# A change to a kernel

A Trainium2 kernel in raw Bass. Each change is traced through the code before it is run; then its result is given, and at the end why.

## The inputs

The reference program's inputs, by name, type and shape:

~~~text
x: float32 [16, 64, 256]
ctx_2048: float32 [16, 64, 256]
mask_BxS2_bk0: bool [16, 64]
g_xattn: float32 [2]
g_ffn: float32 [2]
L0_xattn_w: float32 [256]
L0_xattn_u: float32 [256]
L0_ffn_w_gate_up: float32 [2048, 256]
L0_ffn_w_proj: float32 [256, 1024]
L1_ffn_weight: float32 [256, 256]
L1_ffn_weight_scale: float32 []
L1_ffn_bias: float32 [256]
~~~

## The kernel

This version passes the check below. Parts that the changes do not touch are left out, as marked.

~~~python
from contextlib import ExitStack
import concourse.bass as bass
from concourse import mybir
from concourse.alu_op_type import AluOpType as ALU
ACT = mybir.ActivationFunctionType
AX_X = mybir.AxisListType.X
F32 = mybir.dt.float32
BF16 = mybir.dt.bfloat16
FP16 = mybir.dt.float16
U16 = mybir.dt.uint16
U32 = mybir.dt.uint32
U8 = mybir.dt.uint8
P = 128
LN_EPS = 1e-5
RMS_EPS = 2.0 ** -23
GROUP = 64
SCALE_MIN = 1e-8
WARM_FIRST = 9
WARM_SECOND = 3
WARM_THIRD = 8
WARM_FFN = 10
WARM_LAST = 6
WARM_BETWEEN = 3
BONUS_CAP = 60.0
# ... lines 25 to 28 left out
MASKED = 1e30
def gated_blocks(nc, x, ctx_in, mask, g_xattn, g_ffn, w_decay, u_bonus, w_gate_up, w_proj,
                 w_lin, w_lin_scale, b_lin, out):
    B, T, C = x.shape
    H = w_proj.shape[1]
    NTOK = B * T
    TILES = NTOK // P
    CHUNKS = 2
    TPC = TILES // CHUNKS
    CT = TPC * P
    BPC = B // CHUNKS
    CH = C // P
    HT = H // P
    RG = 4
    PAIRS = 6
    PARTS = [(0, TPC, 2), (TPC, 2, 7), (TPC + 2, 2, 6)]
    PART_UNITS = [(0, HT), (HT, HT // 2), (HT + HT // 2, HT // 2)]
    UNITS = 2 * HT
    XT_COUNT = (CH, CH + 1, CH + 2)
    XT_BANK = (3, 7)
    MIX_BANK = (2, 3, 7)
    MSQ_BANK = (2, 7, 4)
    GU_PAIRS = 4
    assert (C, T, H, CT) == (256, 64, 1024, 512)
    with ExitStack() as ctx:
        def sb(name, shape, dt=F32):
            return ctx.enter_context(nc.sbuf_tensor(name, shape, dt))
        def sem(name):
            return ctx.enter_context(nc.semaphore(name))
        ps = ctx.enter_context(nc.psum_tensor("ps", [P, 8, 512], F32))
        wgu_b = nc.dram_tensor("wgu_b", (2 * H, C), BF16)
        wp_b = nc.dram_tensor("wp_b", (C, H), BF16)
# ... lines 61 to 64 left out
        wgu_raw = sb("wgu_raw", [P, RG, 4, C])
        wp_raw = sb("wp_raw", [P, 2, H])
        wlin_raw = sb("wlin_raw", [P, 2, C])
        wT = sb("wT", [P, PAIRS, 1024], BF16)
# ... lines 69 to 72 left out
        ident = sb("ident", [P, P])
# ... lines 74 to 76 left out
        ones_col = sb("ones_col", [P, 1])
# ... lines 78 to 87 left out
        masked_bias = sb("masked_bias", [P, 1])
# ... lines 89 to 127 left out
        E = sb("E", [P, TILES, P])
# ... lines 129 to 143 left out
        ET = wp_raw[:, 0, :]
# ... lines 145 to 151 left out
        res = xs
        in_x = [sem(f"in_x{i}") for i in range(3)]
        in_ctx = [sem("in_ctx0"), sem("in_ctx1")]
        wgu_cast = [sem(f"wgu_cast{i}") for i in range(RG)]
        wp_cast = sem("wp_cast")
        in_wT = [sem(f"in_wT{i}") for i in range(PAIRS)]
        in_wlin = sem("in_wlin")
        in_w = sem("in_w")
# ... lines 160 to 172 left out
        edges_ready = sem("edges_ready")
# ... lines 174 to 183 left out
        G_ready = sem("G_ready")
# ... lines 185 to 201 left out
        wsc_raw = sem("wsc_raw")
# ... lines 203 to 249 left out
        x_t = x.rearrange("b t c -> (b t) c").rearrange("(i p) c -> p i c", p=P)
        ctx_t = ctx_in.rearrange("b t c -> (b t) c").rearrange("(i p) c -> p i c", p=P)
        out_t = out.rearrange("b t c -> (b t) c").rearrange("(i p) c -> p i c", p=P)
        wgu_rows = w_gate_up.rearrange("(g r) c -> g r c", g=RG)
        wgu_b_rows = wgu_b.rearrange("(g r) c -> g r c", g=RG)
        wlin_t = w_lin.rearrange("(o p) i -> p o i", p=P)
        mask_t = mask.rearrange("(a i two) m -> a i two m", a=1, two=2)
        ROW_GROUPS = [0, 2, 1, 3]
        QUANT_ORDER = (0, 1, 4, 2, 3, 5)
        def gu_bank(n, up):
            return 4 + 2 * (n % 2) + up if n < HT else 4 + (2 * (n - HT) + up) % 3
        def part_of(n):
            return 0 if n < HT else 1 + (n - HT) // (HT // 2)
        def added(n):
            return n - HT - part_of(n) + 1
        def tiles_of(q):
            return slice(PARTS[q][0], PARTS[q][0] + PARTS[q][1])
        def cols_of(q):
            return slice(PARTS[q][0] * P, (PARTS[q][0] + PARTS[q][1]) * P)
        def by_half(a):
            return a.rearrange("p (c t) -> p c t", c=CH)
        def xqt_block(k):
            return by_half(xqt[:, k, :])
        def xqm_block(k):
            return by_half(xqm[:, k, :])
        def xq_block(k):
            return xq[:, :, 2 * k * P:2 * (k + 1) * P]
        block = ctx.enter_context(nc.Block())
        @block.sync
        def _(sp):
            for q in range(2):
                sp.dma_start(xs[:, 2 * q:2 * q + 2, :], x_t[:, 2 * q:2 * q + 2, :]).then_inc(in_x[q], 16)
            sp.dma_start(ctx_sb[:, 0:TPC, :], ctx_t[:, 0:TPC, :]).then_inc(in_ctx[0], 16)
            sp.dma_start(xs[:, TPC:TILES, :], x_t[:, TPC:TILES, :]).then_inc(in_x[2], 16)
            sp.dma_start(ctx_sb[:, TPC:TILES, :], ctx_t[:, TPC:TILES, :]).then_inc(in_ctx[1], 16)
            for p in range(GU_PAIRS):
                g = ROW_GROUPS[p]
                sp.wait_ge(wgu_cast[g], 16)
                for a in range(CH):
                    sp.dma_start(wT[:, p, a * 512:(a + 1) * 512], wgu_b[g * 512:(g + 1) * 512, a * P:(a + 1) * P],
                                 transpose=True).then_inc(in_wT[p], 16)
            sp.wait_ge(wp_cast, 16)
            for ht in range(HT):
                p, o = GU_PAIRS + ht // 4, (ht % 4) * C
                sp.dma_start(wT[:, p, o:o + C], wp_b[:, ht * P:(ht + 1) * P], transpose=True).then_inc(in_wT[p], 16)
            sp.dma_start(wlin_raw[:, :, :], wlin_t).then_inc(in_wlin, 16)
            for k in range(4):
                sp.wait_ge(fin_ready, k + 1)
                sp.dma_start(out_t[:, 2 * k:2 * k + 2, :], res[:, 2 * k:2 * k + 2, :]).then_inc(out_done, 16)
            sp.wait_ge(out_done, 64)
        @block.gpsimd
        def _(pool):
            own = [0]
            def link(ins):
                own[0] += 1
                ins.then_inc(own_p, 1)
                pool.wait_ge(own_p, own[0])
            pool.memset(ident[:, :], 0.0).then_inc(ident_0, 1)
            pool.wait_ge(ident_0, 1)
            pool.affine_select(out=ident[:, :], in_=ident[:, :], compare_op=ALU.not_equal, fill=1.0, base=0,
# ... lines 310 to 312 left out
                      allow_small_or_imprecise_dtypes=True)
            pool.memset(ones_row_b[:, :], 1.0)
            pool.memset(ones_row[:, :], 1.0).then_inc(const_ready, 1)
            def cast_weights(g):
                pool.dma_start(wgu_b_rows[g], wgu_rows[g]).then_inc(wgu_cast[g], 16)
            cast_weights(ROW_GROUPS[0])
            cast_weights(ROW_GROUPS[1])
            pool.memset(kv.rearrange("p k w b t -> p (k w b) t")[:, :, 0:1], 0.0).then_inc(edges_ready, 1)
            def power_and_shift(stage, first, n, count):
                tiles = slice(first, first + n)
                pool.wait_ge(mv_ready[stage], count)
                link(pool.tensor_scalar(ve[:, stage, tiles], mv[:, stage, tiles, 1], LN_EPS, 1.0, ALU.add, ALU.mult))
                link(pool.tensor_tensor(rstd[:, stage, tiles], ve[:, stage, tiles], minus_half[:, 0:n], ALU.pow))
                link(pool.tensor_scalar(nmean[:, tiles], mv[:, stage, tiles, 0], -1.0, 0.0, ALU.mult, ALU.add))
                pool.tensor_tensor(shift[:, tiles], nmean[:, tiles], rstd[:, stage, tiles],
                                   ALU.mult).then_inc(rstd_ready[stage], 1)
            def power(stage, first, n, count):
                tiles = slice(first, first + n)
                pool.wait_ge(mv_ready[stage], count)
                link(pool.tensor_scalar(ve[:, stage, tiles], mv[:, stage, tiles, 1], LN_EPS, 1.0, ALU.add, ALU.mult))
                pool.tensor_tensor(rstd[:, stage, tiles], ve[:, stage, tiles], minus_half[:, 0:n],
                                   ALU.pow).then_inc(rstd_ready[stage], 1)
            def add_bias(k, q):
                pool.wait_ge(xn_ready[3], q + 1)
                pool.tensor_tensor(res[:, 2 * k:2 * k + 2, :], res[:, 2 * k:2 * k + 2, :],
                                   bias_bc[:, :].unsqueeze(1).broadcast_to([P, 2, C]), ALU.add).then_inc(resb_ready, 1)
            power(0, 0, TPC, 1)
            pool.memset(dec[:, :, :], 1.0).then_inc(dec_0, 1)
            pool.wait_ge(dec_0, 1)
            pool.memset(dec.rearrange("p c (b t) -> p c b t", t=T + 1)[:, :, :, 0:1], 0.0).then_inc(dec_0, 1)
            pool.wait_ge(dec_0, 2)
            pool.wait_ge(decay_exp, 1)
            for c in range(CH):
                pool.tensor_scalar(dec[:, c, :], dec[:, c, :], decay[:, c:c + 1], 0.0, ALU.mult,
                                   ALU.add).then_inc(dec_ready, 1)
            pool.memset(masked_bias[:, :], -MASKED).then_inc(edges_ready, 1)
            for g in ROW_GROUPS[2:]:
                cast_weights(g)
            pool.dma_start(wp_b[:, :], w_proj).then_inc(wp_cast, 16)
            power_and_shift(0, TPC, TPC, 2)
            pool.memset(ones_col[:, :], 1.0)
            pool.memset(E[:, :, :], 0.0).then_inc(edges_ready, 1)
            power_and_shift(1, 0, TPC, 1)
            pool.wait_ge(tg_ready, 1)
            pool.tensor_tensor(wls_tg[:, :], wls[:, :], tg[:, 3:4], ALU.mult).then_inc(wls_ready, 1)
# ... lines 358 to 368 left out
            def rms_power(q):
                pool.wait_ge(msq_ready, q + 1)
                pool.tensor_tensor(rinv[:, tiles_of(q)], msq[:, tiles_of(q)], minus_half[:, 0:PARTS[q][1]],
                                   ALU.pow).then_inc(rinv_ready, 1)
            def part_power(stage, q):
                power(stage, PARTS[q][0], PARTS[q][1], q + 1)
# ... lines 375 to 395 left out
        def _(act):
# ... lines 397 to 405 left out
            act.activation(mb_row.rearrange("a i s m -> a (i s m)"), m_row.rearrange("a i s m -> a (i s m)"),
                           ACT.Copy).then_inc(mask_row, 1)
            act.wait_ge(cols_ps, 1)
            act.activation(wls[:, :], wls_col, ACT.Copy)
            act.activation(tg[:, :], gate_cols, ACT.Tanh).then_inc(tg_ready, 1)
            def front_value(h, c):
                act.wait_ge(vT_ready, CH * h + c + 1)
                act.activation(ctxT[:, c, h * CT:(h + 1) * CT], ps[:, 2 + c, :], ACT.Copy).then_inc(ctxT_ready, 1)
            def front_key(k):
                act.wait_ge(kT_ready, k + 1)
                act.activation(kv[:, k, 0, :, 1:T + 1], ps[:, k % CH, :].rearrange("p (b t) -> p b t", t=T),
                               ACT.Exp).then_inc(G_ready, 1)
            def invert(k):
                act.wait_ge(den_ready, k + 1)
                act.activation(den[:, k, :], den[:, k, :], ACT.Ln).then_inc(ln_den, 1)
                act.wait_ge(ln_den, k + 1)
                act.activation(den[:, k, :], den[:, k, :], ACT.Exp, scale=-1.0).then_inc(inv_ready, 1)
            def ln_apply(stage, first, n, count):
                act.wait_ge(rstd_ready[stage], count)
                for i in range(first, first + n):
                    ins = act.activation(xn[:, i, :], res[:, i, :], ACT.Identity, scale=rstd[:, stage, i:i + 1],
                                         bias=shift[:, i:i + 1])
                ins.then_inc(xn_ready_act, 1)
            def scales_in(p):
                act.wait_ge(wsum_ps, p + 1)
                bank = 4 + 2 * (p % 2)
                act.activation(wscale[:, p, :], ps[:, bank:bank + 2, :].rearrange("p a b -> p (a b)"), ACT.Copy,
                               scale=1.0 / GROUP).then_inc(wsc_raw, 1)
            def xn_high(g):
                act.wait_ge(xnT_ps, g + 1)
                if g < CH:
                    act.activation(xhi[:, 0, g, :], ps[:, 2 + g, :], ACT.Copy).then_inc(xhi_ready, 1)
                else:
                    o = (g - CH) * 2 * P
                    act.activation(xhi[:, 1, :, o:o + 2 * P], by_half(ps[:, XT_BANK[g - CH], :]), ACT.Copy).then_inc(xhi_ready, 1)
            def mask_in():
                act.wait_ge(edges_ready, 2)
                act.wait_ge(mask_ps_ready, 1)
                act.activation(mask_add.rearrange("p i m -> p (i m)"), mask_ps, ACT.Identity, scale=MASKED,
                               bias=masked_bias[:, 0:1]).then_inc(mask_ready, 1)
            front_value(0, 0)
            act.wait_ge(cols_ready, 2)
            act.activation(exp_out[:, :], exp_in[:, :], ACT.Exp).then_inc(decay_exp, 1)
            act.wait_ge(edges_ready, 1)
            front_key(0)
            front_value(0, 1)
            front_key(1)
            act.preload_act_table_set("natural_log_exp_and_others")
            mask_in()
            front_value(1, 0)
            front_value(1, 1)
            invert(0)
            scales_in(0)
            scales_in(1)
            invert(1)
            scales_in(2)
            ln_apply(0, TPC, TPC, 2)
            front_key(CH)
            ln_apply(1, 0, TPC, 1)
            front_key(CH + 1)
            scales_in(3)
            xn_high(0)
            xn_high(1)
            scales_in(4)
            act.preload_act_table_set("silu_and_others")
            scales_in(5)
            def silu(n):
                act.wait_ge(gate_ps, n + 1)
                if n >= 2:
                    act.wait_ge(h_ready, n - 1)
                act.activation(sil[:, n % 2, :], ps[:, gu_bank(n, 0), :], ACT.Silu).then_inc(sil_ready, 1)
            def square(n):
                act.wait_ge(h_ready, n + 1)
                if 4 <= n < HT + 3:
                    act.wait_ge(sq_used, n - 3)
                elif n == HT + 3:
                    act.wait_ge(msq_ps, 1)
                elif n >= HT + 4:
                    act.wait_ge(sqsum_ready, added(HT + 3))
                act.activation(squares[n % 4], hidden[n // HT][:, n % HT, :], ACT.Square).then_inc(sq_ready, 1)
            def project_weight(a):
                act.wait_ge(wq_ready, QUANT_ORDER.index(GU_PAIRS + a) + 1)
                act.activation(wpf[:, a, :], wT[:, GU_PAIRS + a, :], ACT.Copy).then_inc(wpf_ready, 1)
            def linear_weight():
                act.wait_ge(wlT_ps, 1)
                act.wait_ge(wls_ready, 1)
                act.activation(wl[:, :, :].rearrange("p c o -> p (c o)"), ps[:, 3, :], ACT.Copy, scale=wls_tg[:, 0:1])
                act.activation(wl_parts[:, 0, :, :].rearrange("p c o -> p (c o)"), ps[:, 3, :], ACT.Copy,
                               scale=wls_tg[:, 0:1]).then_inc(wl_f, 1)
            def bias_spread():
                act.wait_ge(bias_ps, 1)
                act.activation(bias_bc[:, :], ps[:, 0, 0:C], ACT.Copy).then_inc(bias_in, 1)
            def linear_middle():
                act.wait_ge(wl_rest, 1)
                act.activation(wl_parts[:, 1, :, :], wl_res[:, 0, :, :], ACT.Copy).then_inc(wl_mid, 1)
            def q_in(q):
                first, n, bank = PARTS[q]
                if q == 0:
                    for c in range(CH):
                        act.wait_ge(qT_ps, c + 1)
                        act.activation(qT[:, c, cols_of(q)], ps[:, bank + c, :], ACT.Copy).then_inc(qT_ready, 1)
                else:
                    act.wait_ge(qT_ps, XT_COUNT[q])
                    act.activation(qT[:, :, cols_of(q)], by_half(ps[:, bank, :]), ACT.Copy).then_inc(qT_ready, 1)
            def softmax_exp(q):
                act.wait_ge(scs_ready, q + 1)
                for s in range(2):
                    r = slice(64 * s, 64 * s + 64)
                    act.activation(E[r, tiles_of(q), 64 * s:64 * s + 64], scs[r, tiles_of(q), :], ACT.Exp).then_inc(E_ready, 1)
            def attn_in(q):
                first, n, bank = PARTS[q]
                act.wait_ge(ET_ps, q + 1)
                act.activation(ET[:, cols_of(q)], ps[:, bank + (q == 0), 0:n * P], ACT.Copy).then_inc(ET_ready, 1)
            def xn3_in(q):
                first, n, bank = PARTS[q]
                if q == 0:
                    for c in range(CH):
                        act.wait_ge(xn3T_ps, c + 1)
                        act.activation(xn3T[:, c, cols_of(q)], ps[:, bank + c, :], ACT.Copy).then_inc(xn3T_ready, 1)
                else:
                    act.wait_ge(xn3T_ps, XT_COUNT[q])
                    act.activation(xn3T[:, :, cols_of(q)], by_half(ps[:, bank, :]), ACT.Copy).then_inc(xn3T_ready, 1)
            for n in range(UNITS):
                silu(n)
                if n >= 1 and n not in (HT, HT + 4):
                    square(n - 1)
                if n == 1:
                    bias_spread()
                    linear_weight()
                if n == 2:
                    project_weight(0)
                if n == 5:
                    project_weight(1)
                if n in (3, 5):
                    act.preload_act_table_set("natural_log_exp_and_others")
# ... lines 541 to 573 left out
            for k in range(4):
                act.wait_ge(lin_ps, k + 1)
                act.activation(res[:, 2 * k:2 * k + 2, :].rearrange("p i c -> p (i c)"), ps[:, k, :], ACT.Copy).then_inc(fin_ready, 1)
        @block.tensor
        def _(pe):
            def spread_rows():
                pe.wait_ge(in_w, 16)
                pe.wait_ge(in_rows, 64)
                for c in range(CH):
                    pe.matmul(ps[:, 6, 2 * c:2 * c + 2], wu_rows[0:2, c * P:(c + 1) * P], ident[0:2, 0:2], start=True, stop=True)
                pe.matmul(ps[:, 1, 4:9], ones_row[0:1, :], g_row[0:1, 0:5], start=True, stop=True).then_inc(cols_ps, 1)
            def spread_mask():
                pe.wait_ge(mask_row, 1)
                for half in range(2):
                    mm = pe.matmul(ps[64 * half:64 * half + 64, 7, :], ones_row_b[0:1, :], mb_row[0:1, :, half, :],
                                   start=True, stop=True)
                mm.then_inc(mask_ps_ready, 1)
            def front_values(h):
                pe.wait_ge(in_ctx[h], 16)
                for c in range(CH):
                    if h > 0:
                        pe.wait_ge(ctxT_ready, CH * (h - 1) + c + 1)
                    for i in range(TPC):
                        t = pe.transpose(ps[:, 2 + c, i * P:(i + 1) * P],
                                         ctx_sb[:, h * TPC + i, c * P:(c + 1) * P], ident[:, :])
                    t.then_inc(vT_ready, 1)
            def decay_row(h, c):
                if h == 0:
                    if c == 0:
                        pe.wait_ge(const_ready, 1)
                        pe.wait_ge(guard_row, 1)
                    if c == 1:
                        pe.wait_ge(tg_ready, 1)
                else:
                    pe.wait_ge(G_ready, CH * (h - 1) + c + 1)
                pe.matmul(ps[:, c, :], ngrow[0:1, c * P:(c + 1) * P], t_row[0:1, :],
                          start=True, stop=False, skip_group_check=True)
            def front_keys(h, c):
                if h == 0:
                    pe.wait_ge(xn_ready[0], 1)
                else:
                    pe.wait_ge(xn_ready_act, 1)
                for i in range(TPC):
                    mm = pe.matmul(ps[:, c, i * P:(i + 1) * P], xn[:, h * TPC + i, c * P:(c + 1) * P], ident[:, :],
                                   start=False, stop=(i == TPC - 1), skip_group_check=True)
                mm.then_inc(kT_ready, 1)
            def weight_sums(p):
                pe.wait_ge(wabs_ready, p + 1)
                bank = 4 + 2 * (p % 2)
                if p == 1:
                    pe.wait_ge(mask_ready, 1)
                    pe.wait_ge(cols_ready, 2)
                if p >= 2:
                    pe.wait_ge(wsc_raw, p - 1)
                for a in range(2):
                    mm = pe.matmul(ps[:, bank + a, :], group_ones[:, :], wabs[:, p, a * 512:(a + 1) * 512],
                                   start=True, stop=True)
                mm.then_inc(wsum_ps, 1)
            def spread_greatest():
                pe.wait_ge(amax_ready, 1)
                pe.transpose(ps[:, 4, 0:P], amax1[:, :].broadcast_to([P, P]), ident[:, :]).then_inc(aspread_ps, 1)
            def y_back(q):
                first, n, _ = PARTS[q]
                bank = MIX_BANK[q]
                if q == 0:
                    pe.wait_ge(y_ready, CH)
                    pe.wait_ge(ctxT_ready, CHUNKS * CH)
                elif q == 1:
                    pe.wait_ge(y_ready, 2 * CH)
                    pe.wait_ge(wl_f, 1)
                else:
                    pe.wait_ge(h_ready, HT)
                k = CH * (first // TPC)
                for i in range(n):
                    for c in range(CH):
                        o = (i % 2) * C + c * P
                        col = (first + i) % TPC * P
                        t = pe.transpose(ps[:, bank + i // 2, o:o + P], y[:, k + c, col:col + P], ident[:, :])
                    if i % 2:
                        t.then_inc(yT_ready, 1)
            def first_half_xT():
                pe.wait_ge(res_ready[1], 1)
                pe.wait_ge(xn_ready_act, 2)
                for c in range(CH):
                    for i in range(TPC):
                        t = pe.transpose(ps[:, 2 + c, i * P:(i + 1) * P], xn[:, i, c * P:(c + 1) * P], ident[:, :])
                    t.then_inc(xnT_ps, 1)
            def second_half_xT(g):
                pe.wait_ge(res_ready[1], 2 + g)
                pe.wait_ge(xn_ready[1], 1 + g)
                for c in range(CH):
                    for i in range(2):
                        o = c * 2 * P + i * P
                        t = pe.transpose(ps[:, XT_BANK[g], o:o + P], xn[:, TPC + 2 * g + i, c * P:(c + 1) * P], ident[:, :])
                t.then_inc(xnT_ps, 1)
# ... lines 669 to 691 left out
            def gate_up(n):
                j = n % HT
                if n < HT:
                    pe.wait_ge(wq_ready, 2 if j < 4 else 5)
                if n == 0:
                    pe.wait_ge(xlo_ready, CH)
                if n < 2:
                    pe.wait_ge(wsc_raw, PAIRS - 1 + n)
                if n >= HT and n == PART_UNITS[part_of(n)][0]:
                    pe.wait_ge(xlo_ready, CH + part_of(n))
                for up in range(2):
                    bank = gu_bank(n, up)
                    if n >= HT:
                        if up:
                            pe.wait_ge(sil_ready, n)
                        else:
                            pe.wait_ge(h_ready, n - 1)
                    elif n >= 2:
                        if up:
                            pe.wait_ge(h_ready, n - 1)
                        else:
                            pe.wait_ge(sil_ready, n - 1)
                    if n < HT:
                        blocks = [(j, 0, slice(0, CT), 0)]
                    else:
                        o = (part_of(n) - 1) * 2 * P
                        m = 2 * ((n - HT) % (HT // 2))
                        blocks = [(m, 0, slice(o, o + 2 * P), 1), (m + 1, 2 * P, slice(o, o + 2 * P), 1)]
                    for jj, d, cols, h in blocks:
                        p = 2 * (jj // 4) + up
                        out = ps[:, bank, d:d + cols.stop - cols.start]
                        for c in range(CH):
                            w = wT[:, p, c * 512 + (jj % 4) * P:c * 512 + (jj % 4 + 1) * P]
                            pe.matmul(out, w, xhi[:, h, c, cols], start=(c == 0), stop=False)
                            mm = pe.matmul(out, w, xlo[:, h, c, cols], start=False, stop=(c == CH - 1))
                    mm.then_inc(up_ps if up else gate_ps, 1)
            def project(n, halves=(0, 1)):
                q, j = part_of(n), n % HT
                if n == 0:
                    pe.wait_ge(bias_in, 1)
                if n == HT:
                    pe.wait_ge(res_ready[2], 1)
                pe.wait_ge(h_ready, n + 1)
                if q == 0:
                    pe.wait_ge(wpf_ready, 1 + j // 4)
                    for i in range(TPC):
                        o = (i % 2) * C
                        mm = pe.matmul(ps[:, i // 2, o:o + C], h0[:, j, i * P:(i + 1) * P],
                                       wpf[:, j // 4, (j % 4) * C:(j % 4 + 1) * C],
                                       start=(j == 0 and i % 2 == 0), stop=(j == HT - 1), skip_group_check=True)
                else:
                    m = 2 * ((n - HT) % (HT // 2))
                    for e in halves:
                        for i in range(2):
                            o = e * 2 * P + i * P
                            mm = pe.matmul(ps[:, q - 1, i * C:(i + 1) * C], h1[:, j, o:o + P],
                                           wpf[:, (m + e) // 4, ((m + e) % 4) * C:((m + e) % 4 + 1) * C],
                                           start=(m + e == 0 and i == 0), stop=(m + e == HT - 1), skip_group_check=True)
                if n + 1 == sum(PART_UNITS[q]) and halves[-1] == 1:
                    mm.then_inc(proj_ps, 1)
            def unit_squares(n):
                pe.wait_ge(sq_ready, n + 1)
                if n == 0:
                    pe.wait_ge(xlo_ready, CH)
                    pe.wait_ge(edges_ready, 3)
                for i in range(TPC):
                    mm = pe.matmul(ps[:, MSQ_BANK[0], i:i + 1], squares[n % 4][:, i * P:(i + 1) * P], ones_col[:, :],
                                   start=(n == 0 and i == 0), stop=(n == HT - 1), skip_group_check=True)
                if n == HT - 1:
                    mm.then_inc(msq_ps, 1)
                else:
                    mm.then_inc(sq_used, 1)
# ... lines 764 to 771 left out
            def sums_second():
                pe.wait_ge(sqsum_ready, added(HT + 3))
                square_sums(1, sqsum[:, 0, :], True, True)
            def sums_third():
                pe.wait_ge(h_ready, UNITS)
                pe.wait_ge(sqsum_ready, added(UNITS - 2))
                square_sums(2, sqsum[:, 1, :], True, False)
                pe.wait_ge(sq_ready, UNITS)
                square_sums(2, squares[(UNITS - 1) % 4], False, True)
# ... lines 781 to 799 left out
            def attend(q):
# ... lines 801 to 807 left out
                mm.then_inc(att_ps, 1)
            def linear_weight():
                pe.wait_ge(in_wlin, 16)
                for c in range(CH):
                    for o in range(2):
                        t = pe.transpose(ps[:, 3, c * C + o * P:c * C + (o + 1) * P],
                                         wlin_raw[:, o, c * P:(c + 1) * P], ident[:, :])
                t.then_inc(wlT_ps, 1)
            def bias_back():
                pe.wait_ge(bias_ready, 1)
                pe.wait_ge(G_ready, CHUNKS * CH)
                pe.matmul(ps[:, 0, 0:C], ones_row[0:1, :], bg_row[0:1, :], start=True, stop=True).then_inc(bias_ps, 1)
            def residual_back(k):
                pe.wait_ge(resb_ready, k + 1)
                pe.matmul(ps[:, k, :], ident[:, :], res[:, 2 * k:2 * k + 2, :].rearrange("p i c -> p (i c)"),
                          start=True, stop=False, skip_group_check=True)
            def dummies(n, bank):
                for _ in range(n):
                    pe.matmul(ps[:, bank, :], warm[:, 0:P], warm[:, 0:512], start=True, stop=True)
            def keep_warm(n, bank, data):
                for _ in range(n):
                    pe.matmul(ps[:, bank, :], group_ones[:, :], data[:, 0, 0:512], start=True, stop=True)
# ... lines 830 to 836 left out
            front_keys(0, 0)
            decay_row(0, 1)
            front_keys(0, 1)
            spread_mask()
            front_values(1)
            pe.wait_ge(group_ready, 1)
            weight_sums(0)
            weight_sums(1)
            decay_row(1, 0)
            decay_row(1, 1)
            y_back(0)
            weight_sums(2)
            front_keys(1, 0)
            front_keys(1, 1)
            weight_sums(3)
            first_half_xT()
            weight_sums(4)
            weight_sums(5)
            pe.wait_ge(G_ready, CHUNKS * CH)
            dummies(WARM_FFN, 0)
            gate_up(0)
            gate_up(1)
            linear_weight()
            bias_back()
            gate_up(2)
            project(0)
# ... lines 863 to 866 left out
            project(2)
            unit_squares(2)
            project(3)
            gate_up(4)
            unit_squares(3)
            gate_up(5)
            project(4)
            gate_up(6)
            unit_squares(4)
            project(5)
            unit_squares(5)
            y_back(1)
            gate_up(7)
            project(6)
            unit_squares(6)
            second_half_xT(0)
# ... lines 883 to 949 left out
        def _(dve):
            own = [0]
            def step(ins):
                own[0] += 1
                ins.then_inc(own_v, 1)
                return own[0]
            def after(count):
                dve.wait_ge(own_v, count)
            def ln_stats(stage, first, n):
                last = None
                for i in range(first, first + n):
                    if stage == 0 and i % 2 == 0 and i <= TPC:
                        dve.wait_ge(in_x[i // 2], 16)
                    now = step(dve.bn_stats(stats[:, i, :], res[:, i, :]))
                    if i > first:
                        after(last)
                        step(dve.bn_aggr(mv[:, stage, i - 1, :], stats[:, i - 1, :]))
                    last = now
                after(last)
                dve.bn_aggr(mv[:, stage, first + n - 1, :], stats[:, first + n - 1, :]).then_inc(mv_ready[stage], 1)
            def ln_apply(stage, first, n, count):
                dve.wait_ge(mv_ready[stage], count)
                dve.wait_ge(rstd_ready[stage], count)
                for i in range(first, first + n):
                    ins = dve.tensor_scalar(xn[:, i, :], res[:, i, :], mv[:, stage, i, 0:1], rstd[:, stage, i:i + 1],
                                            ALU.subtract, ALU.mult)
                ins.then_inc(xn_ready[stage], 1)
            def wkv(k):
                h, c = k // CH, k % CH
                v = ctxT[:, c, h * CT:(h + 1) * CT].rearrange("p (b t) -> p b t", t=T)
                def scan(w):
                    return dve.tensor_tensor_scan(sums[:, k, w, :, :].rearrange("p b t -> p (b t)"), dec[:, c, :],
                                                  kv[:, k, w, :, :].rearrange("p b t -> p (b t)"), 0.0, ALU.mult, ALU.add)
                def bonus_added(w):
                    return dve.scalar_tensor_tensor(out=ratio[:, w, k, :].rearrange("p (b t) -> p b t", t=T),
                                                    in0=kv[:, k, w, :, 1:T + 1], scalar=gain[:, c:c + 1],
                                                    in1=sums[:, k, w, :, 0:T], op0=ALU.mult, op1=ALU.add)
                dve.wait_ge(G_ready, k + 1)
                if k < CH:
                    dve.wait_ge(dec_ready, c + 1)
                scan(0).then_inc(scan_ready, 1)
                dve.wait_ge(ctxT_ready, k + 1)
                gv = step(dve.tensor_tensor(kv[:, k, 1, :, 1:T + 1], kv[:, k, 0, :, 1:T + 1], v, ALU.mult))
                dve.wait_ge(scan_ready, 2 * k + 1)
                bonus_added(0).then_inc(den_ready, 1)
                after(gv)
                scan(1).then_inc(scan_ready, 1)
                dve.wait_ge(scan_ready, 2 * k + 2)
                bonus_added(1).then_inc(Rv_ready, 1)
            def wkv_out(k):
                dve.wait_ge(Rv_ready, k + 1)
                dve.wait_ge(inv_ready, k + 1)
                dve.tensor_tensor(y[:, k, :], y[:, k, :], den[:, k, :], ALU.mult).then_inc(y_ready, 1)
            def residual(stage, first, n, bank, coef, count):
                for i in range(n):
                    o = (i % 2) * C
                    ins = dve.scalar_tensor_tensor(out=res[:, first + i, :], in0=ps[:, bank + i // 2, o:o + C],
                                                   scalar=coef(first + i), in1=res[:, first + i, :],
                                                   op0=ALU.mult, op1=ALU.add)
                ins.then_inc(res_ready[stage], 1)
                dve.wait_ge(res_ready[stage], count)
            def mix_out(q):
                dve.wait_ge(tg_ready, 1)
                dve.wait_ge(yT_ready, 2 + q)
                residual(1, PARTS[q][0], PARTS[q][1], MIX_BANK[q], lambda i: tg[:, 0:1], q + 1)
            def weights_abs(p):
                dve.wait_ge(in_wT[p], 32 if p < GU_PAIRS else 64)
                dve.tensor_scalar(wabs[:, p, :].bitcast(U16), wT[:, p, :].bitcast(U16), 0x7FFF, None,
                                  ALU.bitwise_and).then_inc(wabs_ready, 1)
            def quant(n):
                p, b = QUANT_ORDER[n], n % 2
                dve.wait_ge(wsc_raw, p + 1)
                after(step(dve.tensor_scalar(wscale[:, p, :], wscale[:, p, :], SCALE_MIN, None, ALU.max)))
                if n >= 2:
                    dve.wait_ge(wq_ready, n - 1)
                after(step(dve.tensor_tensor(wmask[:, b, :], wscale[:, p, :], wabs[:, p, :], ALU.subtract)))
                dve.tensor_tensor(wsign[:, b, :], wmask[:, b, :], wabs[:, p, :], ALU.is_lt)
                after(step(dve.tensor_tensor(wmask[:, b, :], wabs[:, p, :], wmask[:, b, :], ALU.add)))
                after(step(dve.tensor_tensor(wmask[:, b, :], wmask[:, b, :], wsign[:, b, :], ALU.mult)))
                dve.scalar_tensor_tensor(out=wT[:, p, :].bitcast(U32), in0=wT[:, p, :].bitcast(U32), scalar=sign_bits[:, 0:1],
                                         in1=wmask[:, b, :].bitcast(U32), op0=ALU.bitwise_and,
                                         op1=ALU.bitwise_or).then_inc(wq_ready, 1)
            def xn_low(g):
                dve.wait_ge(xhi_ready, g + 1)
                if g < CH:
                    dve.tensor_tensor(xlo[:, 0, g, :], ps[:, 2 + g, :], xhi[:, 0, g, :], ALU.subtract).then_inc(xlo_ready, 1)
                else:
                    o = (g - CH) * 2 * P
                    dve.tensor_tensor(xlo[:, 1, :, o:o + 2 * P], by_half(ps[:, XT_BANK[g - CH], :]), xhi[:, 1, :, o:o + 2 * P],
                                      ALU.subtract).then_inc(xlo_ready, 1)
            def ffn_mul(n):
                dve.wait_ge(sil_ready, n + 1)
                dve.wait_ge(up_ps, n + 1)
                dve.tensor_tensor(hidden[n // HT][:, n % HT, :], ps[:, gu_bank(n, 1), :], sil[:, n % 2, :],
                                  ALU.mult).then_inc(h_ready, 1)
            def mean_square(q):
                dve.wait_ge(msq_ps, q + 1)
                dve.tensor_scalar(msq[:, tiles_of(q)], ps[:, MSQ_BANK[q], 0:PARTS[q][1]], 1.0 / H, RMS_EPS, ALU.mult,
                                  ALU.add).then_inc(msq_ready, 1)
            def ffn_coef(q):
                dve.wait_ge(rinv_ready, q + 1)
                after(step(dve.tensor_scalar(rcoef[:, tiles_of(q)], rinv[:, tiles_of(q)], tg[:, 2:3], None, ALU.mult)))
            def ffn_out(q):
                dve.wait_ge(proj_ps, q + 1)
                residual(2, PARTS[q][0], PARTS[q][1], (0, 0, 1)[q], lambda i: rcoef[:, i:i + 1], q + 1)
# ... lines 1055 to 1073 left out
            def attn_out(q):
                first, n, bank = PARTS[q]
                dve.wait_ge(att_ps, q + 1)
                residual(3, first, n, bank, lambda i: scoef[:, i:i + 1], q + 1)
            def linear_rest():
                dve.wait_ge(wl_f, 1)
                dve.tensor_tensor(wl_res[:, 0, :, :], wl[:, :, :], wl_parts[:, 0, :, :], ALU.subtract).then_inc(wl_rest, 1)
            def linear_last():
                dve.wait_ge(wl_rest, 1)
                dve.wait_ge(wl_mid, 1)
                dve.tensor_tensor(wl_parts[:, 2, :, :], wl_res[:, 0, :, :], wl_parts[:, 1, :, :], ALU.subtract).then_inc(wl_ready, 1)
            def part_stats(stage, q):
                ln_stats(stage, PARTS[q][0], PARTS[q][1])
            def part_apply(stage, q):
                ln_apply(stage, PARTS[q][0], PARTS[q][1], q + 1)
            def greatest(q):
                first, n, _ = PARTS[q]
                dve.wait_ge(xn_ready[3], q + 1)
                return step(dve.tensor_reduce(amax[:, q:q + 1], xn[:, first:first + n, :].rearrange("p i c -> p (i c)"),
                                              AX_X, ALU.max, apply_absolute_value=True))
# ... lines 1094 to 1111 left out
            dve.tensor_scalar(exp_in[:, CH:2 * CH], bonus[:, :], BONUS_CAP, -BONUS_CAP, ALU.min,
                              ALU.max).then_inc(cols_ready, 1)
            wkv(0)
            weights_abs(0)
            weights_abs(1)
            wkv(1)
            wkv_out(0)
            wkv_out(1)
            ln_stats(0, TPC, TPC)
            weights_abs(2)
            mix_out(0)
            ln_stats(1, 0, TPC)
            weights_abs(3)
            quant(0)
            weights_abs(4)
            weights_abs(5)
            quant(1)
            xn_low(0)
            xn_low(1)
            quant(2)
            for n in range(UNITS):
                ffn_mul(n)
                if n == 1:
                    quant(3)
                    wkv(2)
                if n == 3:
                    quant(4)
                    wkv_out(2)
# ... lines 1140 to 1208 left out
            def exponent(k):
                dve.wait_ge(xqb_ready, k + 1)
                return step(dve.tensor_scalar(xqe[:, k, :].bitcast(U16), xqe[:, k, :].bitcast(U16), 0x7F80, None,
                                              ALU.bitwise_and))
            def rounder(k, e):
                after(e)
                return step(dve.tensor_scalar(xqm[:, k, :], xqe[:, k, :], FP8_LEAST_NORMAL, FP8_MAGIC, ALU.max, ALU.mult))
            def shifted(k, m):
                after(m)
                dve.scalar_tensor_tensor(out=xqt_block(k), in0=xn3T[:, :, 2 * k * P:2 * (k + 1) * P],
                                         scalar=finv[:, 0:1], in1=xqm_block(k), op0=ALU.mult,
                                         op1=ALU.add).then_inc(xqt_ready, 1)
            def rounded(k):
                dve.wait_ge(xqt_ready, k + 1)
                dve.tensor_tensor(xq_block(k), xqt_block(k), xqm_block(k), ALU.subtract).then_inc(xq_ready, 1)
# ... lines 1224 to 1230 left out
_INS = ['x', 'ctx_2048', 'mask_BxS2_bk0', 'g_xattn', 'g_ffn', 'L0_xattn_w', 'L0_xattn_u', 'L0_ffn_w_gate_up',
        'L0_ffn_w_proj', 'L1_ffn_weight', 'L1_ffn_weight_scale', 'L1_ffn_bias']
_OUTS = [((16, 64, 256), 'float32')]
def kernel(**inputs):
# ... lines 1235 to 1240 left out
    for name in _INS:
# ... lines 1242 to 1245 left out
        args.append(nc.dram_tensor(f"in_{name}_dram", a.shape, _mybir.dt.from_np(a.dtype), kind="ExternalInput").ap())
    for i, (shape, dtype) in enumerate(_OUTS):
        dt = _mybir.dt.from_np(_np.dtype(dtype))
        args.append(nc.dram_tensor(f"out_{i}_dram", shape, dt, kind="ExternalOutput").ap())
# ... lines 1250 to 1254 left out
~~~

## The check

Each version is built for the chip and then run in the instruction-level simulator with its race detector on. The run must end, and the outputs must be finite and agree with the reference within bounds. A version can fail by a data race, a semaphore race, a deadlock, NaN or inf, wrong values, a read of memory that it has not written, or a refusal by the build. The simulator fills memory that was never written with NaN and refuses most reads of bytes that still belong to an earlier tile. The race detector takes semaphore waits and drains, with what follows from them, as order. Queue order serves between TensorE's matmuls and transposes, except in the row-tile case below; on another engine it does not order a compute instruction's write after an earlier compute instruction's read, whatever the distance. It also counts as data races, when nothing orders them, two engines on one PSUM bank and 32-partition quadrant, reads included; two matmuls from different row tiles of one tiling mode into one bank and quadrant; and two Pool instructions in which different Q7 cores both read or both write the same 16 partitions, the cores being counted from each operand's start partition. A wait on an engine's compute instruction covers its earlier compute instructions. Most reads of SBUF or PSUM bytes last written under another tensor's name are refused, padding included.

## Change 1, to the kernel above

~~~diff
--- before.py
+++ after.py
@@ -49,6 +49,8 @@
     MIX_BANK = (2, 3, 7)
     MSQ_BANK = (2, 7, 4)
     GU_PAIRS = 4
+    ROW_PAIRS = 2
+    WSUM_BANK = (6, 4, 6, 4, 6, 0)
     assert (C, T, H, CT) == (256, 64, 1024, 512)
     with ExitStack() as ctx:
         def sb(name, shape, dt=F32):
@@ -152,7 +154,10 @@
         res = xs
         in_x = [sem(f"in_x{i}") for i in range(3)]
         in_ctx = [sem("in_ctx0"), sem("in_ctx1")]
-        wgu_cast = [sem(f"wgu_cast{i}") for i in range(RG)]
+        in_wgu = [sem("in_wgu0"), sem("in_wgu1")]
+        wgu_cast = [sem("wgu_cast0"), sem("wgu_cast1")]
+        wT_ps = sem("wT_ps")
+        wT_ready = sem("wT_ready")
         wp_cast = sem("wp_cast")
         in_wT = [sem(f"in_wT{i}") for i in range(PAIRS)]
         in_wlin = sem("in_wlin")
@@ -250,6 +255,7 @@
         x_t = x.rearrange("b t c -> (b t) c").rearrange("(i p) c -> p i c", p=P)
         ctx_t = ctx_in.rearrange("b t c -> (b t) c").rearrange("(i p) c -> p i c", p=P)
         out_t = out.rearrange("b t c -> (b t) c").rearrange("(i p) c -> p i c", p=P)
+        wgu_t = w_gate_up.rearrange("(g r p) c -> g p r c", g=RG, p=P)
         wgu_rows = w_gate_up.rearrange("(g r) c -> g r c", g=RG)
         wgu_b_rows = wgu_b.rearrange("(g r) c -> g r c", g=RG)
         wlin_t = w_lin.rearrange("(o p) i -> p o i", p=P)
@@ -281,17 +287,22 @@
                 sp.dma_start(xs[:, 2 * q:2 * q + 2, :], x_t[:, 2 * q:2 * q + 2, :]).then_inc(in_x[q], 16)
             sp.dma_start(ctx_sb[:, 0:TPC, :], ctx_t[:, 0:TPC, :]).then_inc(in_ctx[0], 16)
             sp.dma_start(xs[:, TPC:TILES, :], x_t[:, TPC:TILES, :]).then_inc(in_x[2], 16)
+            sp.dma_start(wgu_raw[:, 0, :, :], wgu_t[ROW_GROUPS[0]]).then_inc(in_wgu[0], 16)
             sp.dma_start(ctx_sb[:, TPC:TILES, :], ctx_t[:, TPC:TILES, :]).then_inc(in_ctx[1], 16)
-            for p in range(GU_PAIRS):
+            sp.dma_start(wgu_raw[:, 1, :, :], wgu_t[ROW_GROUPS[1]]).then_inc(in_wgu[1], 16)
+            def projection_in(p):
+                for ht in range(4 * (p - GU_PAIRS), 4 * (p - GU_PAIRS) + 4):
+                    o = (ht % 4) * C
+                    sp.dma_start(wT[:, p, o:o + C], wp_b[:, ht * P:(ht + 1) * P], transpose=True).then_inc(in_wT[p], 16)
+            sp.wait_ge(wp_cast, 16)
+            projection_in(GU_PAIRS)
+            for p in range(ROW_PAIRS, GU_PAIRS):
                 g = ROW_GROUPS[p]
-                sp.wait_ge(wgu_cast[g], 16)
+                sp.wait_ge(wgu_cast[p - ROW_PAIRS], 16)
                 for a in range(CH):
                     sp.dma_start(wT[:, p, a * 512:(a + 1) * 512], wgu_b[g * 512:(g + 1) * 512, a * P:(a + 1) * P],
                                  transpose=True).then_inc(in_wT[p], 16)
-            sp.wait_ge(wp_cast, 16)
-            for ht in range(HT):
-                p, o = GU_PAIRS + ht // 4, (ht % 4) * C
-                sp.dma_start(wT[:, p, o:o + C], wp_b[:, ht * P:(ht + 1) * P], transpose=True).then_inc(in_wT[p], 16)
+            projection_in(GU_PAIRS + 1)
             sp.dma_start(wlin_raw[:, :, :], wlin_t).then_inc(in_wlin, 16)
             for k in range(4):
                 sp.wait_ge(fin_ready, k + 1)
@@ -313,10 +324,6 @@
                       allow_small_or_imprecise_dtypes=True)
             pool.memset(ones_row_b[:, :], 1.0)
             pool.memset(ones_row[:, :], 1.0).then_inc(const_ready, 1)
-            def cast_weights(g):
-                pool.dma_start(wgu_b_rows[g], wgu_rows[g]).then_inc(wgu_cast[g], 16)
-            cast_weights(ROW_GROUPS[0])
-            cast_weights(ROW_GROUPS[1])
             pool.memset(kv.rearrange("p k w b t -> p (k w b) t")[:, :, 0:1], 0.0).then_inc(edges_ready, 1)
             def power_and_shift(stage, first, n, count):
                 tiles = slice(first, first + n)
@@ -336,22 +343,24 @@
                 pool.wait_ge(xn_ready[3], q + 1)
                 pool.tensor_tensor(res[:, 2 * k:2 * k + 2, :], res[:, 2 * k:2 * k + 2, :],
                                    bias_bc[:, :].unsqueeze(1).broadcast_to([P, 2, C]), ALU.add).then_inc(resb_ready, 1)
-            power(0, 0, TPC, 1)
             pool.memset(dec[:, :, :], 1.0).then_inc(dec_0, 1)
             pool.wait_ge(dec_0, 1)
             pool.memset(dec.rearrange("p c (b t) -> p c b t", t=T + 1)[:, :, :, 0:1], 0.0).then_inc(dec_0, 1)
+            pool.memset(masked_bias[:, :], -MASKED).then_inc(edges_ready, 1)
+            pool.memset(ones_col[:, :], 1.0)
+            pool.memset(E[:, :, :], 0.0).then_inc(edges_ready, 1)
+            power(0, 0, TPC, 1)
             pool.wait_ge(dec_0, 2)
             pool.wait_ge(decay_exp, 1)
             for c in range(CH):
                 pool.tensor_scalar(dec[:, c, :], dec[:, c, :], decay[:, c:c + 1], 0.0, ALU.mult,
                                    ALU.add).then_inc(dec_ready, 1)
-            pool.memset(masked_bias[:, :], -MASKED).then_inc(edges_ready, 1)
-            for g in ROW_GROUPS[2:]:
-                cast_weights(g)
+            pool.wait_ge(in_x[2], 16)
             pool.dma_start(wp_b[:, :], w_proj).then_inc(wp_cast, 16)
+            for p in range(ROW_PAIRS, GU_PAIRS):
+                g = ROW_GROUPS[p]
+                pool.dma_start(wgu_b_rows[g], wgu_rows[g]).then_inc(wgu_cast[p - ROW_PAIRS], 16)
             power_and_shift(0, TPC, TPC, 2)
-            pool.memset(ones_col[:, :], 1.0)
-            pool.memset(E[:, :, :], 0.0).then_inc(edges_ready, 1)
             power_and_shift(1, 0, TPC, 1)
             pool.wait_ge(tg_ready, 1)
             pool.tensor_tensor(wls_tg[:, :], wls[:, :], tg[:, 3:4], ALU.mult).then_inc(wls_ready, 1)
@@ -426,9 +435,12 @@
                     ins = act.activation(xn[:, i, :], res[:, i, :], ACT.Identity, scale=rstd[:, stage, i:i + 1],
                                          bias=shift[:, i:i + 1])
                 ins.then_inc(xn_ready_act, 1)
+            def weights_in(p):
+                act.wait_ge(wT_ps, p + 1)
+                act.activation(wT[:, p, :], ps[:, 4:6, :].rearrange("p a b -> p (a b)"), ACT.Copy).then_inc(wT_ready, 1)
             def scales_in(p):
                 act.wait_ge(wsum_ps, p + 1)
-                bank = 4 + 2 * (p % 2)
+                bank = WSUM_BANK[p]
                 act.activation(wscale[:, p, :], ps[:, bank:bank + 2, :].rearrange("p a b -> p (a b)"), ACT.Copy,
                                scale=1.0 / GROUP).then_inc(wsc_raw, 1)
             def xn_high(g):
@@ -451,24 +463,25 @@
             front_value(0, 1)
             front_key(1)
             act.preload_act_table_set("natural_log_exp_and_others")
+            weights_in(0)
+            invert(0)
             mask_in()
+            weights_in(1)
             front_value(1, 0)
             front_value(1, 1)
-            invert(0)
             scales_in(0)
             scales_in(1)
             invert(1)
+            ln_apply(0, TPC, TPC, 2)
             scales_in(2)
-            ln_apply(0, TPC, TPC, 2)
+            ln_apply(1, 0, TPC, 1)
             front_key(CH)
-            ln_apply(1, 0, TPC, 1)
             front_key(CH + 1)
             scales_in(3)
             xn_high(0)
             xn_high(1)
             scales_in(4)
             act.preload_act_table_set("silu_and_others")
-            scales_in(5)
             def silu(n):
                 act.wait_ge(gate_ps, n + 1)
                 if n >= 2:
@@ -527,13 +540,13 @@
                     act.activation(xn3T[:, :, cols_of(q)], by_half(ps[:, bank, :]), ACT.Copy).then_inc(xn3T_ready, 1)
             for n in range(UNITS):
                 silu(n)
+                if n == 1:
+                    scales_in(5)
+                    bias_spread()
+                    project_weight(0)
+                    linear_weight()
                 if n >= 1 and n not in (HT, HT + 4):
                     square(n - 1)
-                if n == 1:
-                    bias_spread()
-                    linear_weight()
-                if n == 2:
-                    project_weight(0)
                 if n == 5:
                     project_weight(1)
                 if n in (3, 5):
@@ -617,14 +630,24 @@
                     mm = pe.matmul(ps[:, c, i * P:(i + 1) * P], xn[:, h * TPC + i, c * P:(c + 1) * P], ident[:, :],
                                    start=False, stop=(i == TPC - 1), skip_group_check=True)
                 mm.then_inc(kT_ready, 1)
+            def weight_transposes(p):
+                pe.wait_ge(in_wgu[p], 16)
+                if p > 0:
+                    pe.wait_ge(wT_ready, p)
+                for a in range(2):
+                    for i in range(4):
+                        t = pe.transpose(ps[:, 4 + a, i * P:(i + 1) * P], wgu_raw[:, p, i, a * P:(a + 1) * P], ident[:, :])
+                t.then_inc(wT_ps, 1)
             def weight_sums(p):
                 pe.wait_ge(wabs_ready, p + 1)
-                bank = 4 + 2 * (p % 2)
-                if p == 1:
+                bank = WSUM_BANK[p]
+                if p == 0:
                     pe.wait_ge(mask_ready, 1)
                     pe.wait_ge(cols_ready, 2)
                 if p >= 2:
                     pe.wait_ge(wsc_raw, p - 1)
+                if p == PAIRS - 1:
+                    pe.wait_ge(G_ready, CHUNKS * CH)
                 for a in range(2):
                     mm = pe.matmul(ps[:, bank + a, :], group_ones[:, :], wabs[:, p, a * 512:(a + 1) * 512],
                                    start=True, stop=True)
@@ -696,7 +719,7 @@
                 if n == 0:
                     pe.wait_ge(xlo_ready, CH)
                 if n < 2:
-                    pe.wait_ge(wsc_raw, PAIRS - 1 + n)
+                    pe.wait_ge(wsc_raw, PAIRS - 2 + n)
                 if n >= HT and n == PART_UNITS[part_of(n)][0]:
                     pe.wait_ge(xlo_ready, CH + part_of(n))
                 for up in range(2):
@@ -815,7 +838,7 @@
                 t.then_inc(wlT_ps, 1)
             def bias_back():
                 pe.wait_ge(bias_ready, 1)
-                pe.wait_ge(G_ready, CHUNKS * CH)
+                pe.wait_ge(wsc_raw, PAIRS)
                 pe.matmul(ps[:, 0, 0:C], ones_row[0:1, :], bg_row[0:1, :], start=True, stop=True).then_inc(bias_ps, 1)
             def residual_back(k):
                 pe.wait_ge(resb_ready, k + 1)
@@ -837,8 +860,10 @@
             front_keys(0, 0)
             decay_row(0, 1)
             front_keys(0, 1)
+            weight_transposes(0)
             spread_mask()
             front_values(1)
+            weight_transposes(1)
             pe.wait_ge(group_ready, 1)
             weight_sums(0)
             weight_sums(1)
@@ -848,14 +873,14 @@
             weight_sums(2)
             front_keys(1, 0)
             front_keys(1, 1)
+            first_half_xT()
             weight_sums(3)
-            first_half_xT()
             weight_sums(4)
-            weight_sums(5)
             pe.wait_ge(G_ready, CHUNKS * CH)
             dummies(WARM_FFN, 0)
             gate_up(0)
             gate_up(1)
+            weight_sums(5)
             linear_weight()
             bias_back()
             gate_up(2)
@@ -867,16 +892,16 @@
             project(2)
             unit_squares(2)
             project(3)
+            unit_squares(3)
             gate_up(4)
-            unit_squares(3)
             gate_up(5)
+            gate_up(6)
             project(4)
-            gate_up(6)
             unit_squares(4)
+            gate_up(7)
             project(5)
             unit_squares(5)
             y_back(1)
-            gate_up(7)
             project(6)
             unit_squares(6)
             second_half_xT(0)
@@ -1013,7 +1038,10 @@
                 dve.wait_ge(yT_ready, 2 + q)
                 residual(1, PARTS[q][0], PARTS[q][1], MIX_BANK[q], lambda i: tg[:, 0:1], q + 1)
             def weights_abs(p):
-                dve.wait_ge(in_wT[p], 32 if p < GU_PAIRS else 64)
+                if p < ROW_PAIRS:
+                    dve.wait_ge(wT_ready, p + 1)
+                else:
+                    dve.wait_ge(in_wT[p], 32 if p < GU_PAIRS else 64)
                 dve.tensor_scalar(wabs[:, p, :].bitcast(U16), wT[:, p, :].bitcast(U16), 0x7FFF, None,
                                   ALU.bitwise_and).then_inc(wabs_ready, 1)
             def quant(n):
@@ -1113,8 +1141,8 @@
                               ALU.max).then_inc(cols_ready, 1)
             wkv(0)
             weights_abs(0)
+            wkv(1)
             weights_abs(1)
-            wkv(1)
             wkv_out(0)
             wkv_out(1)
             ln_stats(0, TPC, TPC)
@@ -1124,15 +1152,16 @@
             weights_abs(3)
             quant(0)
             weights_abs(4)
-            weights_abs(5)
             quant(1)
             xn_low(0)
             xn_low(1)
+            weights_abs(5)
             quant(2)
             for n in range(UNITS):
                 ffn_mul(n)
                 if n == 1:
                     quant(3)
+                if n == 2:
                     wkv(2)
                 if n == 3:
                     quant(4)
~~~

### Trace

**Step 1, the hunks in diff order.**
- Constants: `ROW_PAIRS = 2`, `WSUM_BANK = (6, 4, 6, 4, 6, 0)`.
- Semaphores: `in_wgu[0..1]`, `wgu_cast` cut to two, `wT_ps`, `wT_ready`. New view `wgu_t`.
- SP: two DMAs fill `wgu_raw[:, 0]` and `wgu_raw[:, 1]`. DMA transposes remain for wT pairs 4, 2, 3, 5, in that order.
- Pool: casts of groups 0 and 2 go. The memsets of `masked_bias`, `ones_col`, `E` move before `power(0, ...)`. `in_x[2]` wait, then the `wp_b` cast, then two casts.
- ACT: `weights_in` (banks 4, 5 to wT), `scales_in` bank by table; `invert(0)`, `ln_apply`, `front_key(CH)` reordered; `scales_in(5)`, `bias_spread`, `project_weight(0)`, `linear_weight` at n == 1 before `square(0)`.
- PE: `weight_transposes`, new waits in `weight_sums`, `gate_up` waits `PAIRS - 2 + n`, `bias_back` waits `wsc_raw` 6. Call order changes around `first_half_xT`, `weight_sums(5)`, and units 3 to 7.
- DVE: `weights_abs` waits `wT_ready` for p < 2; `wkv(1)`, `weights_abs(5)`, `wkv(2)` move.

**Step 2, layout of wT pairs 0 and 1.** `wgu_t` gives `wgu_raw[p, slot, r, c]` = row g·512 + r·128 + p. `pe.transpose(ps[:, 4 + a, i * P:(i + 1) * P], wgu_raw[:, p, i, a * P:(a + 1) * P], ...)` puts row i·128 + j at column i·128 + j of bank 4 + a. `weights_in` flattens both banks, so wT column a·512 + r holds row g·512 + r. The DMA form gave the same. The slots hold groups 0 and 2, as `ROW_GROUPS[0]` and `[1]`. Each transpose output is 128 fp32 columns inside one bank. The values agree.

**Step 3, who orders banks 4 and 5?** Transposes(0) write them, `weights_in(0)` reads after `wT_ps` 1, and transposes(1) wait `wT_ready` 1. `weight_sums(1)` waits `wabs_ready` 2, which follows DVE's wait on `wT_ready` 2. That line closes it. Views of `wgu_raw` and bank uses in left-out lines cannot be checked.

**Step 4, the other weight-sum banks.** p = 0 uses 6, 7 after `mask_ready` 1 and `cols_ready` 2. p = 2 waits `wsc_raw` 1 (bank 6, 7 read), p = 3 waits 2 (4, 5), p = 4 waits 3 (6, 7). p = 5 takes 0, 1 and waits `G_ready` 4, so the four key reads are over. `gate_up(0)` on 4, 5 waits `wsc_raw` 4, which includes `scales_in(3)`; `gate_up(1)` on 6, 7 waits 5, which includes `scales_in(4)`. `bias_back` on bank 0 waits 6, and `project(0)` on 0, 1 waits `bias_in`. No bank conflict in these.

**Step 5, Pool order.** `edges_ready` still counts kv memset 1, `masked_bias` 2, `E` 3. The waits of 1, 2 and 3 keep their meaning, and `ones_col` precedes the third increment. `dec` keeps `dec_0` 1 between its memsets and `dec_0` 2 before the scaling. No Pool wait here depends on something behind it.

**Step 6, does the front cycle?** ACT `invert(0)` needs `den_ready` 1, from `wkv(0)`, which stands before `weights_abs(0)` on DVE. `weights_in(1)` needs transposes(1), whose only ACT needs are `ctxT_ready` 2 and `wT_ready` 1, both earlier. `invert(1)` sits behind `scales_in(1)`, which needs `weights_abs(1)`, after `wkv(1)`; that needs `G_ready` 2 and `ctxT_ready` 2. `y_back(0)` then gets `y_ready` 2. `ln_apply(1, ...)` before `front_key(CH)` needs `mix_out(0)`, fed by `y_back(0)`, ahead on PE. It writes xn tiles 0 to 3, while `front_keys(1, c)` reads tiles 4 to 7. `first_half_xT` needs `xn_ready_act` 2, given before ACT blocks on `front_key(CH)`. The front advances.

**Step 7, units 0 to 2.** PE issues `gate_up(0)`, `gate_up(1)`, `weight_sums(5)`. The last needs `wabs_ready` 6, and DVE runs `weights_abs(5)` before `quant(2)`. ACT after `silu(1)` does `scales_in(5)`, giving `wsc_raw` 6 to `bias_back`. `project_weight(0)` needs `wq_ready` 3, from `quant(2)`, which needs `wsc_raw` 5 from `scales_in(4)`. DVE `wkv(2)` after `ffn_mul(2)` still precedes `wkv_out(2)` at n == 3. No cycle appears.

**Step 8, unit 3 on PE: can `unit_squares(3)` stand before `gate_up(4)`?** The new order is `project(3)`, `unit_squares(3)`, `gate_up(4)`. `unit_squares(3)` begins with `pe.wait_ge(sq_ready, n + 1)`, here sq_ready ≥ 4. The printed increment is in `square(n)`, one per call.

ACT's loop runs `silu(n)` first and then `square(n - 1)`:
- n = 1: `silu(1)`, `square(0)`, sq_ready 1.
- n = 2: `silu(2)`, `square(1)`, sq_ready 2.
- n = 3: `silu(3)`, `square(2)`, sq_ready 3.
- n = 4: `silu(4)`, then `square(3)`, sq_ready 4. HT is 8, so 4 is not among the exclusions 8 and 12.

`silu(4)` starts with `act.wait_ge(gate_ps, n + 1)`, that is gate_ps ≥ 5. Only `mm.then_inc(up_ps if up else gate_ps, 1)` in `gate_up` raises it, once per unit. Calls 0 to 3 give 4. The fifth increment comes from `gate_up(4)`, behind `unit_squares(3)` in PE's own stream.

**Step 9, could something hidden give the missing count?** The left-out PE lines between `project(0)` and `project(2)` would need an extra `gate_up`, yet `gate_up(4)` is printed once, afterwards. Left-out ACT lines in the loop would need `square(3)` before n = 4, while the printed condition issues `square(3)` at n = 4 anyway. The removed order had `gate_up(4)` first, which is what supplied gate_ps 5. The cycle is PE waiting on sq_ready 4, ACT waiting on gate_ps 5. DVE then stops at `ffn_mul(4)`, which waits sil_ready 5. The Trainium skill's page "Debugging Trainium Hangs" names an unsatisfiable set of semaphore waits as one usual cause of kernel-level hangs.

**Step 10, the remaining moved units.** `unit_squares(4)` needs `square(4)` at n = 5, behind `silu(5)`; `gate_up(5)` is ahead of it. `unit_squares(5)` needs `silu(6)`, with `gate_up(6)` ahead. `gate_up(6)` needs sil_ready 5 and h_ready 5, free of `project(4)`. Only unit 3 was placed before its supplier.

**Step 11, weighing.** The early transposes and bank moves are ordered by the lines checked, with a remainder in unseen aliases of `wgu_raw`. The cycle of step 8 holds on every schedule and depends on printed counts. The forecast is a run that stops in the feed-forward part, with PE at `unit_squares(3)` and ACT at `silu(4)`.

Verdict before the run: it deadlocks (chance of passing: 3 in 100).

### Result

The version deadlocked.

~~~text
DeadlockException: Deadlock detected!
simulate(): machine quiescent with 29 timeline(s) still parked — deadlock:
  core 0 I-135: parked on SemWait { wait: SyncWait { sync_type: semaphore, id: 157, ant_name: Some("mv_ready1"), wait_mode: sem_ge_imm, wait_value: Some(2), wait_reg: None }, receive_overhead_ns: 35 }
  core 0 I-1414: parked on SemWait { wait: SyncWait { sync_type: semaphore, id: 182, ant_name: Some("sil_ready"), wait_mode: sem_ge_imm, wait_value: Some(5), wait_reg: None }, receive_overhead_ns: 11 }
  core 0 I-302: parked on SemWait { wait: SyncWait { sync_type: semaphore, id: 180, ant_name: Some("gate_ps"), wait_mode: sem_ge_imm, wait_value: Some(5), wait_reg: None }, receive_overhead_ns: 4 }
[cut]
~~~

## Trying a fix

Step 8 found this fault. The message's parked waits fit it: `gate_ps` 5 is `silu(4)`, `sil_ready` 5 is `ffn_mul(4)`. The list is cut, so the wait for `sq_ready` 4 in `unit_squares(3)` is not shown. `mv_ready1` 2 is a later stage waiting downstream.

~~~diff
--- before.py
+++ after.py
@@ -893,6 +893,6 @@
             unit_squares(2)
             project(3)
+            gate_up(4)
             unit_squares(3)
-            gate_up(4)
             gate_up(5)
             gate_up(6)
~~~

With `gate_up(4)` first, `gate_ps` reaches 5, `silu(4)` runs and `square(3)` brings `sq_ready` to 4. `gate_up(4)` needs only `sil_ready` 3 and `h_ready` 3, both supplied earlier. Units 4 and 5 already have `gate_up(5)` and `gate_up(6)` ahead. The risk is a second fault behind the stop: a race, or a left-out line that uses `wgu_raw` or counts a moved semaphore. Chance of passing: 77 in 100.

The patched version passed the check.

The patched version passed, so the run confirms the cure in the simulator; it was not run on a chip. The patch gives up only the early place of `unit_squares(3)`. ACT could instead issue `square(3)` before `silu(4)`, untried. "needs only `sil_ready` 3 and `h_ready` 3" is false: `gate_up(4)` also waits `wq_ready` 5, from `quant(4)` after `ffn_mul(3)`. Placing the `mv_ready1` 2 wait downstream guesses at a left-out call.

## Why change 1 failed

A wait must not stand ahead of the instruction on its own queue that its increment depends on, here through ACT's `silu(n)` before `square(n - 1)`. The printed loop and wait counts decide this. Before the change, `gate_up(4)` stood ahead of `unit_squares(3)`. A chip would be harmed too: the Trainium skill's page "Debugging Trainium Hangs" lists unsatisfiable semaphore waits as a cause of hangs. Not run.

The trace in hindsight. The forecast was right, and step 8 decided it.

Step 6 has one false phrase, "whose only ACT needs are `ctxT_ready` 2 and `wT_ready` 1". Ahead of `weight_transposes(1)` on TensorE, `spread_mask()` waits `mask_row` 1 and `decay_row(0, 1)` waits `tg_ready` 1. ACT gives both before its front calls, so the conclusion holds.

"Calls 0 to 3 give 4" in step 8 rests partly on left-out lines, because `gate_up(3)` is not printed; the parked wait for 5 agrees with it. The failing run reached `silu(4)`, so the doubt whether the reordered front could advance is settled for the simulator. The pass of the patched version also settles there the remainder of steps 3 and 11, the unseen uses of `wgu_raw`.

To carry over. When calls on one engine are reordered in a software pipeline, follow each moved wait through the other engine's loop to the increment that feeds it, and check that this increment does not depend on an instruction issued behind the wait in the same queue.
